# A change to a kernel

A Trainium2 kernel in raw Bass. Each change is traced through the code before it is run; then its result is given, and at the end why.

## The inputs

From the reference program:

~~~python
kernel_name = 'mk_flamingo_gated_d2_seqx_r4_a7a548'
~~~

The reference program's inputs, by name, type and shape:

~~~text
x: float32 [16, 256, 256]
ctx_1024: float32 [16, 256, 256]
g_xattn: float32 [2]
g_ffn: float32 [2]
L0_xattn_igate_w: float32 [8, 768]
L0_xattn_igate_b: float32 [8]
L0_xattn_fgate_w: float32 [8, 768]
L0_xattn_fgate_b: float32 [8]
L0_xattn_ln_scale: float32 [256]
L0_ffn_W_fc: float32 [1024, 256]
L0_ffn_b_fc: float32 [1024]
L0_ffn_A_fc: float32 [16, 256]
L0_ffn_B_fc: float32 [1024, 16]
L0_ffn_W_proj: float32 [256, 1024]
L0_ffn_b_proj: float32 [256]
L0_ffn_A_proj: float32 [16, 1024]
L0_ffn_B_proj: float32 [256, 16]
L1_xattn_Wq: float32 [256, 256]
L1_xattn_Wkv: float32 [256, 512]
L1_xattn_Wc: float32 [256, 256]
L1_ffn_router_w: float32 [256, 8]
L1_ffn_router_b: float32 [8]
L1_ffn_w1: float32 [8, 256, 512]
L1_ffn_b1: float32 [8, 512]
L1_ffn_w2: float32 [8, 512, 256]
L1_ffn_b2: float32 [8, 256]
L1_ffn_sw1: float32 [2, 256, 512]
L1_ffn_sb1: float32 [2, 512]
L1_ffn_sw2: float32 [2, 512, 256]
L1_ffn_sb2: float32 [2, 256]
~~~

## The kernel

This version passes the check below. Parts that the changes do not touch are left out, as marked.

~~~python
from contextlib import ExitStack
import numpy as np
import concourse.bass as bass
from concourse import mybir
from concourse.alu_op_type import AluOpType as ALU
F32 = mybir.dt.float32
F32R = mybir.dt.float32r
BF16 = mybir.dt.bfloat16
ACT = mybir.ActivationFunctionType
AX = mybir.AxisListType
RMAX = bass.bass_isa.ReduceOp.max
P = 128
# ... lines 13 to 21 left out
def after(engine, semaphore, value):
    if not isinstance(value, int) or value > 0:
        engine.wait_ge(semaphore, value)
# ... lines 25 to 37 left out
    def __init__(self, engine, semaphore, per, passed=None):
        self.engine, self.semaphore, self.per, self.passed = engine, semaphore, per, passed
# ... lines 40 to 49 left out
def pipeline(engine, count, order, parts, head=3):
# ... lines 51 to 63 left out
class Mlstm:
    B, S, D, H = 16, 256, 256, 8
    DH = D // H
    J = S // P
    LO = 32
    ROWS = LO + H
class FirstInputs:
    def __init__(self, nc, ctx, ctx_in, ctx_t, ln_scale, ln_s, m_dram):
        S, D, H, J = Mlstm.S, Mlstm.D, Mlstm.H, Mlstm.J
        sem = cleared_semaphores(nc, ctx, "ah_")
# ... lines 74 to 80 left out
    def load_inputs(self, sync):
        sync.dma_start(self.kt[:], self.ctx_t[:, :, 0:Mlstm.S]).then_inc(self.kt_loaded, 16)
# ... lines 83 to 86 left out
class LoraWeights:
    LATE = 2
    def __init__(self, nc, ctx, w_fc_t, rank):
        def sb(name, shape, dt=F32R):
            return ctx.enter_context(nc.sbuf_tensor("b_" + name, shape, dt))
        self.R, self.D, self.FF = rank, 256, w_fc_t.shape[2]
        self.KD, self.KF = self.D // P, self.FF // P
# ... lines 94 to 102 left out
    def hold_zt(self, nc, ctx):
        self.zt_hi, self.zt_lo = [ctx.enter_context(nc.sbuf_tensor(f"b_zt_{part}", [P, self.KD, 4 * P], F32R, side="right"))
                                  for part in ("hi", "lo")]
# ... lines 106 to 113 left out
class GateRows:
    HALVES = 2
    LAST = 2
    def __init__(self, nc, ctx, tok_all, ident, m_dram):
        B, S, H, J = Mlstm.B, Mlstm.S, Mlstm.H, Mlstm.J
        def sb(name, shape):
            return ctx.enter_context(nc.sbuf_tensor("ar_" + name, shape, F32))
        sem = cleared_semaphores(nc, ctx, "ar_")
        self.N = B * H // self.HALVES
        self.zero, self.f, self.gate_i = sb("zero", [P, S]), sb("f", [P, S]), sb("gate_i", [P, S])
        self.size, self.small = sb("size", [P, S]), sb("small", [P, S])
        self.cs, self.a, self.m, self.thr = sb("cs", [P, S]), sb("a", [P, S]), sb("m", [P, S]), sb("thr", [P, S])
        self.last_rows = sb("last_rows", [Mlstm.ROWS, self.LAST * S])
# ... lines 127 to 137 stand in the diff
            engine.wait_ge(self.placed[k + i], 64 * n)
    def sizes(self, dve, k):
        self.wait_placed(dve, k)
        f = self.part(self.f, k)
        dve.scalar_tensor_tensor(out=self.part(self.size, k), in0=f, scalar=-1.0, in1=f, op0=ALU.mult, op1=ALU.max).then_inc(self.size_done, 1)
    def logarithms(self, act, k):
        small = self.part(self.small, k)
        act.wait_ge(self.size_done, k + 1)
        act.activation(small, self.part(self.size, k), ACT.Exp, scale=-1.0).then_inc(self.exp_done, 1)
        act.wait_ge(self.exp_done, k + 1)
        act.activation(small, small, ACT.Ln, bias=1.0).then_inc(self.ln_done, 1)
    def scans(self, dve, k):
        step = Chain(dve, self.scan, 2)
        step.begin(k)
        f, small, log_f = self.part(self.f, k), self.part(self.small, k), self.part(self.size, k)
        cs, a, m = self.part(self.cs, k), self.part(self.a, k), self.part(self.m, k)
# ... lines 154 to 156 left out
        step(dve.tensor_tensor_scan(cs, log_f, self.part(self.zero, k), 0.0, ALU.add, ALU.add))
        dve.tensor_tensor(a, self.part(self.gate_i, k), cs, ALU.subtract).then_inc(self.a_done, 1)
        dve.wait_ge(self.a_done, k + 1)
        dve.tensor_tensor_scan(m, a, a, -3e38, ALU.max, ALU.max).then_inc(self.m_done, 1)
        dve.wait_ge(self.m_done, k + 1)
        dve.scalar_tensor_tensor(out=small, in0=cs, scalar=-1.0, in1=m, op0=ALU.mult, op1=ALU.subtract).then_inc(self.max_done, 1)
# ... lines 163 to 178 stand in the diff
        sync.dma_start(self.m_dram[b * k:b * (k + 1)].rearrange("b h s -> (b h) s"), self.part(self.m, k)).then_inc(self.m_kept[k], 16)
def phase_mlstm(nc, x_all, tanh_g, ident, half_neg, passed, kept, src, lora, ctx_in, ctx_t, gate_w, gate_b, ln_scale):
    B, S, H, J = Mlstm.B, Mlstm.S, Mlstm.H, Mlstm.J
    with ExitStack() as ctx:
        qt_all = ctx.enter_context(nc.sbuf_tensor("a_qt_all", [P, J, B * S], F32))
        m_dram = nc.dram_tensor("a_maxima", [B, H, S], F32, kind="Internal").ap()
        tok_all = ctx.enter_context(nc.sbuf_tensor("a_tok_all", [P, 2, J, B * H], F32))
        first = FirstInputs(nc, ctx, ctx_in, ctx_t, ln_scale, lora.ln_s, m_dram)
        rows = GateRows(nc, ctx, tok_all, ident, m_dram)
        mlstm_gates(nc, src, x_all, tanh_g, ident, half_neg, ctx_t, gate_w, gate_b, qt_all, rows, lora, first)
        lora.hold_zt(nc, kept)
        mlstm_heads(nc, x_all, tanh_g, ident, half_neg, ctx_in, ctx_t, qt_all, m_dram, tok_all, rows, lora, first)
def mlstm_gates(nc, src, x_all, tanh_g, ident, half_neg, ctx_t, gate_w, gate_b, qt_all, rows, lora, first):
    B, S, D, H, J, LO, ROWS = Mlstm.B, Mlstm.S, Mlstm.D, Mlstm.H, Mlstm.J, Mlstm.LO, Mlstm.ROWS
    T = 2 * J
    TOK = T * P
    STEPS = B // 2
    KR = 4
    R, G = lora.R, lora.G
    with ExitStack() as ctx:
        def sb(name, shape, dt=F32):
            return ctx.enter_context(nc.sbuf_tensor("ag_" + name, shape, dt))
        def bank(name, shape):
            return ctx.enter_context(nc.psum_tensor("ag_" + name, shape, F32))
        sem = cleared_semaphores(nc, ctx, "ag_")
        lora.hold_w2(nc, ctx)
        gate_raw = sb("gate_raw", [P, 4])
        wg_raw, wg = sb("wg_raw", [P, 6, 2 * H]), sb("wg", [P, 4, ROWS])
        gb = sb("gb", [ROWS, 1])
# ... lines 208 to 211 left out
        g_rows = sb("g_rows", [ROWS, (B - rows.LAST) * S])
# ... lines 213 to 218 left out
        g_ps = [bank(f"g{u}", [P, TOK]) for u in range(2)]
        tok_ps = bank("tok", [P, 2, J, rows.N])
# ... lines 221 to 223 left out
        x_loaded, kt_loaded = [sem(f"x_loaded{n}") for n in range(STEPS)], [sem(f"kt_loaded{u}") for u in range(KR)]
        w_loaded = [sem(f"w_loaded{i}") for i in range(2)]
        down_loaded, up_loaded, b_loaded, b2_scaled = sem("down_loaded"), sem("up_loaded"), sem("b_loaded"), sem("b2_scaled")
        padded, up_padded, down_hi_done, down_lo_done = sem("padded"), sem("up_padded"), sem("down_hi_done"), sem("down_lo_done")
        inverted, up_hi_done, up_lo_done = sem("inverted"), sem("up_hi_done"), sem("up_lo_done")
        amax_done, amax_wide_done, amax_turned, amax_all, prep, rounded = sem("amax_done"), sem("amax_wide_done"), sem("amax_turned"), sem("amax_all"), sem("prep"), sem("rounded")
        stats_done, mv_done, var_eps, rstd_done = sem("stats_done"), sem("mv_done"), sem("var_eps"), sem("rstd_done")
        z_done, tz_done, qt_done, gates_done, rows_done = sem("z_done"), sem("tz_done"), sem("qt_done"), sem("gates_done"), sem("rows_done")
# ... lines 232 to 244 stand in the diff
                sync.dma_start(x_all[:, T * n:T * n + T, :], xv[:, T * n:T * n + T, :]).then_inc(x_loaded[n], 16)
            def load_kt(n):
# ... lines 247 to 257 left out
            for n in range(3, STEPS):
                load_x(n)
                if n < KR:
                    load_kt(n)
            first.load_inputs(sync)
# ... lines 263 to 274 stand in the diff
                sync.wait_ge(rows.placed[k], 64 * (SCANNED, PLACED - SCANNED)[k])
        @block.gpsimd
        def _(pool):
            pool.memset(gb[:], 0.0).then_inc(built, 1)
# ... lines 279 to 285 left out
            pool.memset(lora.down[:].bitcast(F32), 0.0).then_inc(padded, 1)
# ... lines 287 to 292 left out
            for n in range(STEPS):
                rstds(n)
            pool.wait_ge(built, 2)
            pool.wait_ge(padded, 1)
            pool.wait_ge(filled, 3)
        @block.scalar
        def _(act):
# ... lines 300 to 304 left out
            act.dma_start(gb[0:H, :], gate_cols[H:2 * H, :]).then_inc(gb_loaded, 16)
            act.dma_start(gb[LO:ROWS, :], gate_cols[0:H, :]).then_inc(gb_loaded, 16)
# ... lines 307 to 310 left out
            def turn(n):
                for c in range(2):
                    act.wait_ge(tz_done, 2 * n + c + 1)
# ... lines 314 to 320 stand in the diff
                act.activation(lora.up[0:3 * G, cols], up_raw[:, cols], ACT.Identity, scale=inv2[0:3 * G, i:i + 1]).then_inc(up_hi_done, 1)
            act.wait_ge(up_loaded, 16)
            act.wait_ge(gb_loaded, 32)
            for n in range(STEPS):
                turn(n)
                gates(n)
                if n in (4, 6):
# ... lines 328 to 337 stand in the diff
            steps = [0]
            def chained(ins):
# ... lines 340 to 380 left out
            def split_down():
                dve.wait_ge(down_loaded, 16)
                dve.wait_ge(padded, 1)
                for c in range(lora.KD):
                    copies = lora.down[:, c, 0:3 * G].rearrange("p (g k r) -> p g k r", g=3, k=2)
                    row = down_raw[:, c:c + 1, :].broadcast_to([P, 3, R])
                    dve.tensor_copy(copies[:, :, 0, :], row).then_inc(down_hi_done, 1)
                    dve.wait_ge(down_hi_done, c + 1)
                    dve.tensor_tensor(copies[:, :, 1, :], row, copies[:, :, 0, :], ALU.subtract).then_inc(down_lo_done, 1)
# ... lines 390 to 394 left out
            def raise_lo(i):
                cols = slice(0, lora.FF) if i == 0 else slice(lora.FF, lora.FF + D)
# ... lines 397 to 408 left out
            for at, g in ((0, H), (LO, 0)):
                dve.tensor_copy(wg[:, 0:2, at:at + H], wg_raw[:, 0:2, g:g + H])
                ins = dve.tensor_tensor(wg[:, 2:4, at:at + H], wg_raw[:, 2:4, g:g + H], wg_raw[:, 4:6, g:g + H], ALU.add)
            ins.then_inc(ready, 1)
            for i in range(STEPS + 1):
                if i < STEPS:
# ... lines 415 to 426 left out
                if i == 5:
                    scales(1)
# ... lines 429 to 442 stand in the diff
            dve.wait_ge(up_padded, 1)
            dve.wait_ge(b2_scaled, 1)
        @block.tensor
        def _(pe):
            def turn(n):
                u = n % 2
                pe.wait_ge(z_done, T * n + T)
                after(pe, qt_done, 2 * (n - 1))
                for c in range(2):
                    for t in range(T):
                        mm = pe.transpose(tz[u][c][:, t * P:(t + 1) * P], z[u][:, t, c * P:(c + 1) * P], ident[:])
                    mm.then_inc(tz_done, 1)
# ... lines 455 to 458 left out
            def context_part(n):
                pe.wait_ge(kt_loaded[n % KR], 16 * (n // KR + 1))
                after(pe, rows_done, n - 1)
                for c in range(2):
                    pe.matmul(g_ps[n % 2][0:ROWS, :], wg[:, 2 + c, :], kt[n % KR][:, c, :], start=(c == 0), stop=False)
            def query_part(n):
                pe.wait_ge(qt_done, 2 * (n + 1))
                for c in range(2):
                    mm = pe.matmul(g_ps[n % 2][0:ROWS, :], wg[:, c, :], qt_all[:, c, n * TOK:(n + 1) * TOK], start=False, stop=(c == 1))
# ... lines 468 to 470 left out
            for n in range(STEPS):
                context_part(n)
                if n >= 1:
                    query_part(n - 1)
# ... lines 475 to 482 stand in the diff
    W = S + P
    R = 2
    QUAD = P // DH
# ... lines 486 to 491 left out
    PAIR = 2
    GROUPS = H * SLOT // P
    GH = H // GROUPS
    with ExitStack() as ctx:
        def sb(name, shape, dt=F32):
            return ctx.enter_context(nc.sbuf_tensor("a_" + name, shape, dt))
        sem = cleared_semaphores(nc, ctx, "a_")
# ... lines 499 to 517 left out
        hvt = [ctx.enter_context(nc.psum_tensor(f"a_hvt{i}", [P, 512], F32)) for i in range(2)]
        hv = hp[:].rearrange("p j (h d) -> p j h d", d=SLOT)
        tok_ps = hvt[0][:, S:2 * S].rearrange("p (k j r) -> p k j r", k=2, j=J)
# ... lines 521 to 526 left out
        ot_done, turned = sem("ot_done"), sem("turned")
# ... lines 528 to 532 left out
        b_zt_done, b_zt_hi_done, b_zt_lo_done = [sem(f"b_{k}") for k in ("zt_done", "zt_hi_done", "zt_lo_done")]
        b_stats, b_mv, b_rstd = sb("b_stats", [P, BT, 6]), sb("b_mv", [P, BT, 2]), sb("b_rstd", [P, BT])
        block = ctx.enter_context(nc.Block())
# ... lines 536 to 541 stand in the diff
                if n == 3:
                    rows.keep_maxima(sync, 1)
                if n == B // 2:
# ... lines 545 to 602 left out
        def _(act):
            def keep_outputs(n, g):
                u = n % R
                act.wait_ge(cv_done, n * H + GH * (g + 1))
                after(act, turned, n - 1)
                act.activation(ot[u][:, g, :], hvt[g % 2][:, 0:S], ACT.Copy).then_inc(ot_done, 1)
            def decays(n, h):
                u, k = n % MR, n * H + h
                after(act, c_done, k + 1 - DR)
                act.activation(decay[:, h % DR, 0:S], mb[u][:, h, :], ACT.Exp, scale=-1.0,
# ... lines 613 to 622 stand in the diff
                        keep_outputs(n - 1, 0)
                        keep_outputs(n - 1, 1)
                    if n > 0 and h == H - 2:
# ... lines 626 to 630 left out
                if n == 1:
                    rows.thresholds(act, 1)
# ... lines 633 to 639 left out
        def _(dve):
# ... lines 641 to 643 left out
            def weigh(n, h):
# ... lines 645 to 648 left out
                at, banks = slice(h, h + PAIR), slice(h % QUAD, h % QUAD + PAIR)
                dve.scalar_tensor_tensor(out=c_mat[:, at, :], in0=qk[:, banks, 0:W], scalar=SCALE, in1=decay[:, at, :],
                                         op0=ALU.mult, op1=ALU.mult).then_inc(c_done, PAIR)
            def normalise(n):
                post_step.begin(n)
                dve.wait_ge(turned, n + 1)
                thr = tok_all[:, 1, :, n * H:(n + 1) * H]
# ... lines 656 to 685 left out
            def one_more(n, half):
                if STATS_AT <= n < STATS_AT + BT:
                    (ffn_aggregate if half else ffn_stat)(n - STATS_AT)
                if Z_AT <= n < Z_AT + BT and half:
                    ffn_norm(n - Z_AT)
            for n in range(B):
# ... lines 692 to 697 stand in the diff
                if n >= 2:
                    h_stat(n - 2)
                one_more(n, 0)
                for h in range(QUAD, H, PAIR):
                    weigh(n, h)
# ... lines 703 to 709 stand in the diff
            for c in range(lora.KD):
                dve.wait_ge(b_zt_hi_done, c + 1)
# ... lines 712 to 717 left out
        def _(pe):
            def scores(n, c):
                u = n % R
                cols = slice(n * S, (n + 1) * S)
                for i in range(QUAD):
                    after(pe, c_done, n * H + QUAD * (c - 1) + i + 1)
                    rows = slice(DH * i, DH * (i + 1))
                    pe.matmul(qk[:, i, 0:S], kt[u][rows, c, 0:P], qt_all[rows, c, cols], start=True, stop=True)
                for i in range(QUAD):
                    rows = slice(DH * i, DH * (i + 1))
# ... lines 728 to 742 left out
            def turn_outputs(n):
# ... lines 744 to 748 left out
                mm.then_inc(turned, 1)
            for _ in range(WARM):
                pe.matmul(hp[:, 0, :], ident[:], x_all[:, 0:2, :].rearrange("p j d -> p (j d)"), start=True, stop=True)
# ... lines 752 to 757 stand in the diff
                scores(n, 1)
# ... lines 759 to 766 stand in the diff
                for g in range(GROUPS // 2):
                    values(n, g)
# ... lines 769 to 777 left out
class AttnInputs:
    J, S, D, H = 2, 256, 256, 16
    FIRST = 3
    HALF, PARTS = 64, 3
# ... lines 782 to 784 left out
    def __init__(self, nc, ctx, kept, t):
        def sb(name, shape, dt=F32):
            return ctx.enter_context(nc.sbuf_tensor("c_" + name, shape, dt, side="right"))
        J, S, D = self.J, self.S, self.D
# ... lines 789 to 795 left out
        self.q_split = {part: sb(f"q_{part}", [P, 2, S], F32R) for part in ("hi", "lo")}
        self.k_split = {part: sb(f"k_{part}", [P, 2, S], F32R) for part in ("hi", "lo")}
        self.q_placed, self.k_placed, self.minus_placed = [kept.enter_context(nc.semaphore(f"c_{k}_placed0")) for k in ("q", "k", "minus")]
    def place(self, queue, split, parts, part, dst, placed):
        for r in range(self.PARTS):
            for k in range(2):
                if parts[r] == part:
                    row = self.HALF * k + r
                    queue.dma_start(dst[row:row + self.K3 - r:self.PARTS, :, :].bitcast(F32),
                                    split[part][:, k, :].bitcast(F32)).then_inc(placed, 16)
    def place_minus(self, queue, dst, placed):
        for k in range(2):
            row = self.HALF * k + self.K3
            queue.dma_start(dst[row:row + 2, :, :].bitcast(F32), self.minus[:]).then_inc(placed, 16)
def phase_lora_ffn(nc, x_all, tanh_g, ident, half_neg, passed, lora, attn):
    D, FF, G, WIDE = lora.D, lora.FF, lora.G, lora.WIDE
    T = 4
    TOK = T * P
    CHUNKS = x_all.shape[1] // T
    KD, KF = D // P, FF // P
# ... lines 816 to 818 left out
    LAST = T - 1
    HT = lora.late_hn.shape[1]
    with ExitStack() as ctx:
        def sb(name, shape, dt=F32):
            return ctx.enter_context(nc.sbuf_tensor("b_" + name, shape, dt))
        def bank(name, shape):
            return ctx.enter_context(nc.psum_tensor("b_" + name, shape, F32))
        sem = cleared_semaphores(nc, ctx, "b_")
# ... lines 827 to 839 left out
        turned = bank("turned", [P, TOK])
# ... lines 841 to 845 left out
        padded, sums_done, low2_kept = sem("padded"), sem("sums_done"), sem("low2_kept")
        low2_turned, low2_hi_done, low2_lo_done = sem("low2_turned"), sem("low2_hi_done"), sem("low2_lo_done")
        hid_done, gelu_full = sem("hid_done"), sem("gelu_full")
        gelu_hi = sem("gelu_hi")
# ... lines 850 to 862 left out
        S = attn.S
# ... lines 864 to 869 left out
        def _(sync):
            sync.dma_start(attn.c_raw[0][:], attn.ctx_t[:, :, 0:attn.S]).then_inc(c_loaded[0], 16)
            for k, part in enumerate(attn.parts):
                sync.dma_start(w_raw[:, :, D * k:D * (k + 1)], part).then_inc(w_loaded, 16)
# ... lines 874 to 886 left out
        def _(act):
            def split_zt(n, some=range(KD)):
                for c in some:
                    act.wait_ge(zt_done, n * KD + c + 1)
                    act.activation(zt_hi[:, c, :], turned[:], ACT.Copy).then_inc(zt_hi_done, 1)
# ... lines 892 to 899 left out
            def gelu(n, m):
                act.wait_ge(hid_done, n * KF + m + 1)
                act.wait_ge(gelu_lo, n * KF + m + 1)
                act.activation(g_full[:, m % GR, :], hid[m % HR][:], ACT.Gelu,
                               bias=b1[:, m:m + 1]).then_inc(gelu_full, 1)
                act.activation(g_hi[:, m, :], hid[m % HR][:], ACT.Gelu,
                               bias=b1[:, m:m + 1]).then_inc(gelu_hi, 1)
# ... lines 907 to 1248 left out
class RoutedRows:
    TILES = 4
    E, KD, FF = 8, 2, 512
    def __init__(self, nc, ctx, router_w, w1_in):
        def sb(name, shape, dt=F32R):
            return ctx.enter_context(nc.sbuf_tensor("d_" + name, shape, dt))
# ... lines 1255 to 1258 left out
def phase_attention(nc, x_all, ident, half_neg, attn, routed):
    B, S, D, H = 16, 256, 256, 16
    DH = D // H
    J = S // P
# ... lines 1263 to 1265 left out
    OSLOT = 32
    QUAD = P // OSLOT
    QUADS = H // QUAD
    R = 3
# ... lines 1270 to 1274 left out
    PLACED = 16 * 2 * PARTS
    with ExitStack() as ctx:
        def sb(name, shape, dt=F32):
            return ctx.enter_context(nc.sbuf_tensor("c_" + name, shape, dt))
        sem = cleared_semaphores(nc, ctx, "c_")
# ... lines 1280 to 1293 left out
        def pb(name, shape):
            return ctx.enter_context(nc.psum_tensor("c_" + name, shape, F32))
# ... lines 1296 to 1331 left out
        def _(sync):
# ... lines 1333 to 1347 left out
            def place_maxima(n):
                sync.wait_ge(m_row_done, n + 1)
                for k in range(2):
                    row = HALF * k + K3
# ... lines 1352 to 1479 left out
        def _(dve):
# ... lines 1481 to 1514 left out
            def divide(n, half):
# ... lines 1516 to 1518 left out
                turned = even_bank(n)[:].rearrange("p j (h r) -> p j h r", r=OSLOT)
# ... lines 1520 to 1758 left out
def moe_sizes(x_all, router_w, w2_in):
    class S:
        D, E, NE, FF = 256, router_w.shape[2], w2_in.shape[0], w2_in.shape[2] * P
        TILES = x_all.shape[1]
        T = 2
        TOK = T * P
        CHUNKS = TILES // T
        KD, KF = D // P, FF // P
        TOP = 2
        ROWS = (TILES + T) * P
        PAIR_TILES = TOP * TILES // T + E - 1
# ... lines 1770 to 1774 left out
def phase_moe(nc, x_all, tanh_g, ident, half_neg, passed, routed, router_w, router_b, w1_in, b1_in, w2_in, b2_in, out):
    S = moe_sizes(x_all, router_w, w2_in)
    z_rows = nc.dram_tensor("d_z_rows", [(S.E + 1) * S.ROWS, S.D], F32, kind="Internal").ap()
    y_rows = nc.dram_tensor("d_y_rows", [S.PAIR_TILES * S.TOK, S.D], F32, kind="Internal").ap()
    zt_kept = nc.dram_tensor("d_zt_kept", [S.CHUNKS, P, 2, S.KD * S.TOK], F32, kind="Internal").ap()
    with ExitStack() as ctx:
        def sb(name, shape, dt=F32):
            return ctx.enter_context(nc.sbuf_tensor("d_" + name, shape, dt))
        sem = cleared_semaphores(nc, ctx, "d_")
        class M:
# ... lines 1785 to 1787 left out
            tiles_at = sb("tiles_at", [1, 2, S.PAIR_TILES], mybir.dt.int32)
# ... lines 1789 to 1795 left out
            z_in = [sb(f"z_in{u}", [P, S.T, S.D]) for u in range(2)]
# ... lines 1797 to 1804 left out
            banks = [ctx.enter_context(nc.psum_tensor(f"d_bank{i}", [P, 512], F32)) for i in range(8)]
            z_in_loaded = [sem(f"z_in_loaded{u}") for u in range(2)]
            e_loaded = [sem(f"e_loaded{u}") for u in range(2)]
        route = moe_route(nc, S, M, ctx, sem, x_all, tanh_g, ident, half_neg, routed, w1_in, router_b, b1_in, w2_in, b2_in, z_rows, zt_kept)
# ... lines 1809 to 1836 left out
def moe_route(nc, S, M, ctx, sem_of, x_all, tanh_g, ident, half_neg, routed, w1_in, router_b, b1_in, w2_in, b2_in, z_rows, zt_kept):
    E, NE, KD, KF, FF, D, T, TOK, TOP = S.E, S.NE, S.KD, S.KF, S.FF, S.D, S.T, S.TOK, S.TOP
    TILES, CHUNKS = S.TILES, S.CHUNKS
# ... lines 1840 to 1845 left out
    GT = 4 * T
# ... lines 1847 to 1851 left out
    def sb(name, shape, dt=F32):
        return ctx.enter_context(nc.sbuf_tensor("dr_" + name, shape, dt))
    def sem(name):
        return sem_of("r_" + name)
# ... lines 1856 to 1876 left out
    both = [sb(f"both{u}", [P, GT + 1, E], BF16) for u in range(2)]
    row, row_k = sb("row", [P, GT, E]), sb("row_k", [P, GT, TOP, E])
# ... lines 1879 to 1892 left out
    with nc.sbuf_tensor("dr_z", [P, TILES - routed.TILES, D], F32) as z:
# ... lines 1894 to 1906 left out
    route, ranked = sem("route"), sem("ranked")
    hid_done, gelu_hi, gelu_full, gelu_lo = sem("hid_done"), sem("gelu_hi"), sem("gelu_full"), sem("gelu_lo")
    y_done, x_added = sem("y_done"), sem("x_added")
    scattered = [sem(f"scattered{i}") for i in range(2)]
    zt_stored, zt_loaded = [sem(f"zt_stored{u}") for u in range(ZR)], [sem(f"zt_loaded{u}") for u in range(2)]
    weights_loaded = [sem(f"weights_loaded{i}") for i in range(len(LOADED))]
    split_hi, first_hi, split_lo, tables_done = sem("split_hi"), sem("first_hi"), sem("split_lo"), sem("tables_done")
    padded, zeros_set = sem("padded"), sem("zeros_set")
# ... lines 1915 to 1918 left out
    def on_sync(sync):
        for dst, src in ((b1[:], b1_in), (rb[:], router_b.partition_broadcast(P))):
            sync.dma_start(dst, src).then_inc(small_loaded, 16)
        sync.dma_start(w2_raw, w2_in[E]).then_inc(shared_loaded, 16)
        sync.wait_ge(pool_ready, 1)
        for at in (0, S.BIAS_LO):
            sync.dma_start(b_raw2[at:at + NE, :], b2_in).then_inc(bias_loaded, 16)
# ... lines 1926 to 1930 left out
        def keep(r):
            sync.wait_ge(zt_lo_done, r + 1)
            for k, part in enumerate((zt_hi, zt_lo)):
                sync.dma_start(zt_kept[r, :, k], part[r % ZR][:].rearrange("p c t -> p (c t)").bitcast(F32)).then_inc(zt_stored[r % ZR], 16)
# ... lines 1935 to 1939 left out
        def clear_rows(some):
            sync.wait_ge(zeros_set, 1)
            sync.wait_ge(pads_done, 2)
            for e in some:
                row = sync.value_load(pad_i[:, e:e + 1], min_val=0, max_val=(E + 1) * S.ROWS - TOK)
                sync.dma_start(z_rows[bass.ds(row, TOK), :].rearrange("(t p) d -> p t d", p=P), zeros[:]).then_inc(padded, 16)
# ... lines 1946 to 1958 left out
                load_expert(LOAD_AT.index(h))
        sync.wait_ge(tables_done, 1)
# ... lines 1961 to 1966 stand in the diff
        def rstds(q):
            pool.wait_ge(mv_done, PT * (q + 1))
# ... lines 1969 to 1971 left out
        def scatter(i):
            group, place = i // GT, i % GT
            if place == 0:
                pool.wait_ge(pos_done, group + 1)
            apart = 5 * place // 2 if group == GROUPS - 1 else place
            pool.wait_ge(gelu_hi, KF * (2 * group + 3) + apart)
            for k in range(TOP):
                at = TOP * i + k
                pool.indirect_dma_start(z_rows, bass.IndirectOffsetOnAxis(ap=pos_i[:, at:at + 1], axis=0), z_tile(i),
                                        None).then_inc(scattered[2 * i // TILES], 16)
# ... lines 1982 to 1991 left out
        pool.iota(M.count[:], pattern=[[S.ROWS, E]], base=0, channel_multiplier=0, allow_small_or_imprecise_dtypes=True)
        pool.iota(base[:], pattern=[[S.ROWS, E + 1]], base=0, channel_multiplier=0, allow_small_or_imprecise_dtypes=True)
# ... lines 1994 to 1998 left out
        for h in range(CHUNKS):
            if PT * (h + 3) < TILES:
                rstds(h + 3)
# ... lines 2002 to 2014 stand in the diff
            after(act, zt_stored[r % ZR], 32 * (r // ZR))
            after(act, gates_done, r - ZR + 1)
            if ZR <= r < ZR + DIRECT:
                act.wait_ge(hid_done, KF * (r - ZR + 1))
            act.activation(zt_hi[r % ZR][:], zt_ps[r % 2][:], ACT.Copy).then_inc(zt_hi_done, 1)
        def hidden(n, m):
# ... lines 2021 to 2024 left out
            act.activation(g_full[:, m % GR, :], hid_bank(n, m)[:, 0:TOK], ACT.Gelu, bias=b1[:, E, m:m + 1]).then_inc(gelu_full, 1)
            act.activation(g_hi[n % 2][:, m, :], hid_bank(n, m)[:, 0:TOK], ACT.Gelu, bias=b1[:, E, m:m + 1]).then_inc(gelu_hi, 1)
# ... lines 2027 to 2042 left out
        turn(0)
        turn(1)
# ... lines 2045 to 2066 left out
    def on_vector(dve, turn_experts, own_experts):
# ... lines 2068 to 2082 left out
        def turn(r):
            dve.wait_ge(zt_hi_done, r + 1)
            dve.tensor_tensor(zt_lo[r % ZR][:], zt_ps[r % 2][:], zt_hi[r % ZR][:], ALU.subtract).then_inc(zt_lo_done, 1)
        def hidden(n, m):
            dve.wait_ge(gelu_hi, n * KF + m + 1)
# ... lines 2088 to 2114 left out
        def rank(g):
# ... lines 2116 to 2123 left out
            dve.tensor_copy(pos_i[:, TOP * GT * g:TOP * GT * (g + 1)], here.rearrange("p t k -> p (t k)")).then_inc(pos_done, 1)
# ... lines 2125 to 2188 left out
        for done in (stats_done, mv_done, z_done):
# ... lines 2190 to 2250 left out
    def on_tensor(pe, turn_experts):
        def turn(r):
            pe.wait_ge(z_done, T * (r + 1))
            after(pe, zt_lo_done, r - 1)
            for t in range(T):
                for c in range(KD):
                    mm = pe.transpose(zt_ps[r % 2][:, c, t * P:(t + 1) * P], z_tile(T * r + t)[:, c * P:(c + 1) * P], ident[:])
            mm.then_inc(zt_done, 1)
# ... lines 2259 to 2362 left out
    stage.small_loaded, stage.scattered, stage.split_lo, stage.tables_done = small_loaded, scattered, split_lo, tables_done
    stage.gelu_lo, stage.y_done, stage.x_added, stage.exp_done, stage.den, stage.diff = gelu_lo, y_done, x_added, exp_done, den, diff
    return stage
def moe_experts(nc, S, M, ctx, sem_of, route, ident, passed, w1_in, w2_in, z_rows, y_rows, zt_kept):
    E, KD, KF, FF, D, T, TOK = S.E, S.KD, S.KF, S.FF, S.D, S.T, S.TOK
    HR, AHEAD = 4, 2
    ORDER = (("load_w", 3), ("begin", 1), ("split_w", 2), ("load", 4), ("turn_in", 2), ("first", 1), ("second", 0))
    def sem(name):
        return sem_of("e_" + name)
    def one(name, shape, dt=F32):
        return ctx.enter_context(nc.sbuf_tensor(f"de_{name}", shape, dt))
    def sb(name, shape, dt=F32):
        return [one(f"{name}{u}", shape, dt) for u in range(2)]
    z, w_raw, w_hi, w_lo, bias = M.z_in, M.e_raw, M.e_hi, M.e_lo, M.e_bias
# ... lines 2377 to 2390 left out
    own_done, hid_done, gelu_full, gelu_hi, gelu_lo = sem("own_done"), sem("hid_done"), sem("gelu_full"), sem("gelu_hi"), sem("gelu_lo")
# ... lines 2392 to 2407 left out
    def turn_pe(pe, i=0, u=0):
        after(pe, zt_lo_done, i - 1)
        if prepared(i):
            pe.wait_ge(M.z_in_loaded[u], 16)
# ... lines 2412 to 2417 left out
    def pick_bias(dve, i, u):
        after(dve, y_done, i - 1)
        dve.tensor_scalar(own[u][:], M.ones[:], M.own[:, bass.ds(i, 1)], None, ALU.mult).then_inc(own_done, 1)
# ... lines 2421 to 2423 left out
    def on_sync(sync):
        def load_w(i, u):
            if prepared(i):
                return
            if isinstance(i, int) and i < 2 * AHEAD:
                sync.wait_ge(route.split_lo, E)
            after(sync, w_lo_done, i - 3)
            e = sync.value_load(M.tiles_at[:, 0, bass.ds(i, 1)], min_val=0, max_val=E - 1)
            sync.dma_start(w_raw[u][:], w1_in[bass.ds(e, 1)].rearrange("e p f -> p (e f)")).then_inc(w_loaded[u], 16)
# ... lines 2433 to 2435 left out
        def store(i, u):
            if isinstance(i, int) and i == LAST_TILE - 1:
                sync.wait_ge(hid_done, KF * LAST_TILE)
                for n in (1, 2):
# ... lines 2440 to 2447 stand in the diff
        pipeline(sync, S.PAIR_TILES, ORDER, {"load_w": load_w, "second": store})
    def on_gpsimd(pool):
        def split_w(i, u):
# ... lines 2451 to 2454 left out
            pool.tensor_copy(bias[u][:], w_raw[u][:, KD * FF:KD * FF + KF]).then_inc(w_hi_done, 1)
            pool.tensor_copy(w_hi[u][:], w_raw[u][:, 0:KD * FF]).then_inc(w_hi_done, 1)
        def load(i, u):
# ... lines 2458 to 2460 left out
            row = pool.value_load(M.tiles_at[:, 1, bass.ds(i, 1)], min_val=0, max_val=(E + 1) * S.ROWS - TOK)
            pool.dma_start(z[u][:], z_rows[bass.ds(row, TOK), :].rearrange("(t p) d -> p t d", p=P)).then_inc(z_loaded[u], 16)
        pipeline(pool, S.PAIR_TILES, ORDER, {"split_w": split_w, "load": load})
    def on_scalar(act):
# ... lines 2465 to 2467 left out
        def gelu(i, u, m):
            act.wait_ge(hid_done, KF * i + m + 1)
            after(act, gelu_lo, KF * (i - 1) + m + 1)
            if m == 0:
                if prepared(i):
                    act.wait_ge(route.gelu_lo, KF * S.CHUNKS)
                    act.wait_ge(route.y_done, S.CHUNKS - 1 + i)
                after(act, y_done, i - 1)
            act.activation(g_full[:, m, :], hid[m][:, 0:TOK], ACT.Gelu, bias=bias[u][:, m:m + 1]).then_inc(gelu_full, 1)
            act.activation(g_hi[u][:, m, :], hid[m][:, 0:TOK], ACT.Gelu, bias=bias[u][:, m:m + 1]).then_inc(gelu_hi, 1)
# ... lines 2478 to 2486 left out
    def on_vector(dve):
# ... lines 2488 to 2495 left out
        def low_part(i, u, m):
            dve.wait_ge(gelu_hi, KF * i + m + 1)
# ... lines 2498 to 2518 left out
    def on_tensor(pe):
# ... lines 2520 to 2529 left out
        def begin(i, u):
            pe.wait_ge(zt_lo_done, i + 1)
            if prepared(i):
                pe.wait_ge(route.split_lo, E)
# ... lines 2534 to 2539 left out
        def second(i, u):
            e = pe.value_load(M.tiles_at[:, 0, bass.ds(i, 1)], min_val=0, max_val=E - 1)
            if prepared(i):
                pe.wait_ge(route.split_lo, E + 2)
                pe.wait_ge(route.x_added, S.CHUNKS - 1 + i)
# ... lines 2545 to 2562 left out
def moe_combine(nc, S, M, sem_of, route, experts, x_all, tanh_g, zt_kept, y_rows, out):
    E, NE, KD, KF, FF, D, T, TOK, TOP = S.E, S.NE, S.KD, S.KF, S.FF, S.D, S.T, S.TOK, S.TOP
# ... lines 2565 to 2568 left out
    def sem(name):
        return sem_of("c_" + name)
# ... lines 2571 to 2573 left out
    rows = [M.w2_lo[:, u].bitcast(F32) for u in range(RR)]
# ... lines 2575 to 2578 left out
    hid_done, gelu_hi, gelu_full, gelu_lo = sem("hid_done"), sem("gelu_hi"), sem("gelu_full"), sem("gelu_lo")
# ... lines 2580 to 2600 left out
    def on_gpsimd(pool):
        for u in range(2):
            pool.wait_ge(experts.stored[u], 16 * ((S.PAIR_TILES + 1 - u) // 2))
# ... lines 2604 to 2610 stand in the diff
    def on_scalar(act):
        act.wait_ge(experts.gelu_lo, KF * S.PAIR_TILES)
        act.wait_ge(experts.y_done, S.PAIR_TILES)
        for n in range(CHUNKS):
            for m in range(KF):
# ... lines 2616 to 2619 left out
                act.activation(g_full[:, m % GR, :], hid[m % HR][:, 0:TOK], ACT.Gelu, bias=b1[:, NE - 1, m:m + 1]).then_inc(gelu_full, 1)
                act.activation(g_hi[n % 2][:, m, :], hid[m % HR][:, 0:TOK], ACT.Gelu, bias=b1[:, NE - 1, m:m + 1]).then_inc(gelu_hi, 1)
    def on_vector(dve):
        chain = Chain(dve, prob_done, 4)
        chain.begin(0)
        def probabilities():
            second = M.prob[:, :, 1:2].rearrange("p t a -> p (t a)")
            first = M.prob[:, :, 0:1].rearrange("p t a -> p (t a)")
            dve.wait_ge(route.exp_done, 1)
            chain(dve.tensor_scalar(route.diff[:], route.den[:], 1.0, None, ALU.add))
            chain(dve.reciprocal(route.diff[:], route.diff[:]))
            chain(dve.tensor_scalar(first, route.diff[:], tanh_g[:, 3:4], None, ALU.mult))
            chain(dve.tensor_tensor(second, first, route.den[:], ALU.mult))
        def hidden(n):
            for m in range(KF):
                dve.wait_ge(gelu_hi, n * KF + m + 1)
                dve.wait_ge(gelu_full, n * KF + m + 1)
                dve.tensor_tensor(g_lo[n % 2][:, m, :], g_full[:, m % GR, :], g_hi[n % 2][:, m, :], ALU.subtract).then_inc(gelu_lo, 1)
        def weigh(n):
            dve.wait_ge(gathered[n % RR], 16 * T * TOP * (n // RR + 1))
            for k in range(TOP):
                if k > 0:
                    dve.wait_ge(weighed, T * (TOP * n + k))
# ... lines 2643 to 2646 left out
        def outputs(n):
            dve.wait_ge(weighed, T * TOP * (n + 1))
# ... lines 2649 to 2711 left out
def flamingo_kernel(nc, t, out, phases="ABCD"):
    with ExitStack() as ctx:
        x_all = ctx.enter_context(nc.sbuf_tensor("x_all", [P, 32, 256], F32))
        tanh_g = ctx.enter_context(nc.sbuf_tensor("tanh_g", [P, 4], F32))
        ident = ctx.enter_context(nc.sbuf_tensor("ident", [P, P], F32))
        half_neg = ctx.enter_context(nc.sbuf_tensor("half_neg", [P, 8], F32))
# ... lines 2718 to 2777 left out
~~~

## The check

Each version is built for the chip and then run in the instruction-level simulator with its race detector on. The run must end, and the outputs must be finite and agree with the reference within bounds. A version can fail by a data race, a semaphore race, a deadlock, NaN or inf, wrong values, a read of memory that it has not written, or a refusal by the build. The simulator fills memory that was never written with NaN and refuses most reads of bytes that still belong to an earlier tile. The race detector takes semaphore waits and drains, with what follows from them, as order. Queue order serves between TensorE's matmuls and transposes, except in the row-tile case below; on another engine it does not order a compute instruction's write after an earlier compute instruction's read, whatever the distance. It also counts as data races, when nothing orders them, two engines on one PSUM bank and 32-partition quadrant, reads included; two matmuls from different row tiles of one tiling mode into one bank and quadrant; and two Pool instructions in which different Q7 cores both read or both write the same 16 partitions, the cores being counted from each operand's start partition. A wait on an engine's compute instruction covers its earlier compute instructions. Most reads of SBUF or PSUM bytes last written under another tensor's name are refused, padding included.

## Change 1, to the kernel above

~~~diff
--- before.py
+++ after.py
@@ -127,11 +127,20 @@
         self.placed = [sem(f"placed{k}") for k in range(3)]
         self.zero_set, self.size_done, self.exp_done, self.ln_done = sem("zero_set"), sem("size_done"), sem("exp_done"), sem("ln_done")
         self.scan, self.a_done, self.m_done, self.max_done = sem("scan"), sem("a_done"), sem("m_done"), sem("max_done")
-        self.thr_done, self.turned, self.tok_done = sem("thr_done"), sem("turned"), sem("tok_done")
+        self.thr_done = sem("thr_done")
+        self.turned, self.tok_done = [sem(f"turned{i}") for i in range(2)], [sem(f"tok_done{i}") for i in range(2)]
         self.m_kept = [sem(f"m_kept{k}") for k in range(self.HALVES)]
         self.tok_all, self.ident, self.m_dram = tok_all, ident, m_dram
     def part(self, tile, k):
         return tile[self.N * k:self.N * (k + 1), :]
+    def place(self, queue, n, source, placed):
+        H, S, LO = Mlstm.H, Mlstm.S, Mlstm.LO
+        for at, dst in ((0, self.f), (LO, self.gate_i)):
+            for b in range(2):
+                row = H * (2 * n + b)
+                queue.dma_start(dst[row:row + H, :], source[at:at + H, b * S:(b + 1) * S]).then_inc(placed, 16)
+    def place_last(self, queue):
+        self.place(queue, Mlstm.B // 2 - 1, self.last_rows[:], self.placed[2])
     def wait_placed(self, engine, k):
         steps = ((4,), (3, 1))[k]
         for i, n in enumerate(steps):
@@ -163,16 +172,16 @@
     def thresholds(self, act, k):
         act.wait_ge(self.max_done, k + 1)
         act.activation(self.part(self.thr, k), self.part(self.small, k), ACT.Exp).then_inc(self.thr_done, 1)
-    def turn(self, pe, k, out):
+    def turn(self, pe, i, k, out):
         corner = self.ident[self.N * k:self.N * (k + 1), self.N * k:self.N * (k + 1)]
-        for i, (rows, done) in enumerate(((self.a, self.a_done), (self.thr, self.thr_done))):
-            pe.wait_ge(done, k + 1)
-            for j in range(Mlstm.J):
-                mm = pe.transpose(out[:, i, j, :], self.part(rows, k)[:, j * P:(j + 1) * P], corner)
-        mm.then_inc(self.turned, 1)
-    def keep_turned(self, dve, k, out):
-        dve.wait_ge(self.turned, k + 1)
-        dve.tensor_copy(self.tok_all[:, :, :, self.N * k:self.N * (k + 1)], out).then_inc(self.tok_done, 1)
+        rows, done = ((self.a, self.a_done), (self.thr, self.thr_done))[i]
+        pe.wait_ge(done, k + 1)
+        for j in range(Mlstm.J):
+            mm = pe.transpose(out[:, j, :], self.part(rows, k)[:, j * P:(j + 1) * P], corner)
+        mm.then_inc(self.turned[i], 1)
+    def keep_turned(self, dve, i, k, out):
+        dve.wait_ge(self.turned[i], k + 1)
+        dve.tensor_copy(self.tok_all[:, i, :, self.N * k:self.N * (k + 1)], out).then_inc(self.tok_done[i], 1)
     def keep_maxima(self, sync, k):
         b = Mlstm.B // self.HALVES
         sync.wait_ge(self.m_done, k + 1)
@@ -232,13 +241,10 @@
         block = ctx.enter_context(nc.Block())
         xv = src.x.rearrange("b (j p) d -> p (b j) d", p=P)
         SCANNED, PLACED = STEPS // 2, STEPS - 1
-        def gate_rows(n, some):
-            return g_rows[some, n * TOK:(n + 1) * TOK] if n < PLACED else rows.last_rows[some, :]
-        def place_rows(queue, n, at, dst):
-            placed = rows.placed[0 if n < SCANNED else 1 if n < PLACED else 2]
-            for b in range(2):
-                row = H * (2 * n + b)
-                queue.dma_start(dst[row:row + H, :], gate_rows(n, slice(at, at + H))[:, b * S:(b + 1) * S]).then_inc(placed, 16)
+        def gate_rows(n):
+            return g_rows[:, n * TOK:(n + 1) * TOK] if n < PLACED else rows.last_rows[:]
+        def place_rows(queue, n):
+            rows.place(queue, n, gate_rows(n), rows.placed[0 if n < SCANNED else 1])
         @block.sync
         def _(sync):
             def load_x(n):
@@ -263,12 +269,10 @@
             for n in range(STEPS):
                 if n + KR < STEPS:
                     load_kt(n + KR)
-                sync.wait_ge(rows_done, n + 1)
-                place_rows(sync, n, 0, rows.f)
                 if n < PLACED:
-                    place_rows(sync, n, LO, rows.gate_i)
-                if n == STEPS - 2:
-                    rows.keep_maxima(sync, 0)
+                    sync.wait_ge(rows_done, n + 1)
+                    place_rows(sync, n)
+            rows.keep_maxima(sync, 0)
             sync.wait_ge(rows.m_kept[0], 16)
             first.load_maxima(sync)
             for k in range(2):
@@ -314,7 +318,7 @@
                     act.activation(qt_all[:, c, n * TOK:(n + 1) * TOK], tz[n % 2][c][:], ACT.Copy).then_inc(qt_done, 1)
             def gates(n):
                 act.wait_ge(gates_done, n + 1)
-                act.activation(gate_rows(n, slice(0, ROWS)), g_ps[n % 2][0:ROWS, :], ACT.Identity, bias=gb[:]).then_inc(rows_done, 1)
+                act.activation(gate_rows(n), g_ps[n % 2][0:ROWS, :], ACT.Identity, bias=gb[:]).then_inc(rows_done, 1)
             def raise_hi(i):
                 cols = slice(0, lora.FF) if i == 0 else slice(lora.FF, lora.FF + D)
                 act.wait_ge(inverted, i + 1)
@@ -328,10 +332,7 @@
                     raise_hi(0 if n == 4 else 1)
                 if n == 5:
                     rows.logarithms(act, 0)
-                if n == 6:
-                    rows.thresholds(act, 0)
             act.wait_ge(rows_done, STEPS)
-            place_rows(act, STEPS - 1, LO, rows.gate_i)
             act.wait_ge(b_loaded, 32)
         @block.vector
         def _(dve):
@@ -429,14 +430,13 @@
                     scale_by_tanh()
                 if i == 6:
                     rows.sizes(dve, 0)
-                if i == 7:
+                if i == STEPS:
                     rows.scans(dve, 0)
-                if i == STEPS:
                     quantise(1)
+                    rows.keep_turned(dve, 0, 0, tok_ps[:, 0])
                     raise_lo(0)
                     raise_lo(1)
-                    rows.keep_turned(dve, 0, tok_ps[:])
-            dve.wait_ge(rows.tok_done, 1)
+            dve.wait_ge(rows.tok_done[0], 1)
             dve.wait_ge(rounded, 2)
             dve.wait_ge(down_lo_done, lora.KD + 1)
             dve.wait_ge(up_lo_done, 2)
@@ -475,8 +475,8 @@
                 if n in (1, 4):
                     turn_amax(0 if n == 1 else 1)
                 turn(n)
-            rows.turn(pe, 0, tok_ps)
             query_part(STEPS - 1)
+            rows.turn(pe, 0, 0, tok_ps[:, 0])
 def mlstm_heads(nc, x_all, tanh_g, ident, half_neg, ctx_in, ctx_t, qt_all, m_dram, tok_all, rows, lora, first):
     B, S, D, H, DH, J = Mlstm.B, Mlstm.S, Mlstm.D, Mlstm.H, Mlstm.DH, Mlstm.J
     SCALE = float(DH) ** -0.5
@@ -536,6 +536,7 @@
         cv = ctx_in.rearrange("b (j p) d -> b p j d", p=P)
         @block.sync
         def _(sync):
+            rows.place_last(sync)
             for n in range(1, B):
                 u = n % R
                 after(sync, decay_done, 2 * (n + 1 - MR) * H)
@@ -613,10 +614,11 @@
                                bias=tok_all[:, 0, 0, k:k + 1]).then_inc(decay_done, 1)
                 act.activation(decay[:, h % DR, S:W], mb_late[u][:, h, :], ACT.Exp, scale=-1.0,
                                bias=tok_all[:, 0, 1, k:k + 1]).then_inc(decay_done, 1)
+            rows.thresholds(act, 0)
             for n in range(B):
                 act.wait_ge(masked, 2 * (n + 1))
                 if n == B // 2:
-                    act.wait_ge(rows.tok_done, 2)
+                    act.wait_ge(rows.tok_done[0], 2)
                 for h in range(H):
                     decays(n, h)
                     if n > 0 and h == H // 2 - 1:
@@ -692,6 +694,7 @@
                 for h in range(0, QUAD, PAIR):
                     weigh(n, h)
                 if n == 0:
+                    rows.keep_turned(dve, 1, 0, tok_ps[:, 1])
                     rows.sizes(dve, 1)
                 if n == 1:
                     rows.scans(dve, 1)
@@ -703,7 +706,8 @@
                 if n >= 2:
                     h_norm(n - 2)
                 if n == 2:
-                    rows.keep_turned(dve, 1, tok_ps)
+                    for i in (1, 0):
+                        rows.keep_turned(dve, i, 1, tok_ps[:, i])
                 if n >= 1:
                     normalise(n - 1)
                 one_more(n, 1)
@@ -752,6 +756,9 @@
             for n in range(B):
                 pe.wait_ge(kt_loaded[n % R], 16 * (n // R + 1))
                 scores(n, 0)
+                if n == 0:
+                    rows.turn(pe, 1, 0, tok_ps[:, 1])
+                    pe.wait_ge(rows.tok_done[1], 1)
                 if n > 0:
                     for g in range(GROUPS // 2, GROUPS):
                         values(n - 1, g)
@@ -759,8 +766,10 @@
                 if n > 0:
                     turn_outputs(n - 1)
                 if n == 2:
-                    rows.turn(pe, 1, tok_ps)
-                    pe.wait_ge(rows.tok_done, 2)
+                    for i in range(2):
+                        rows.turn(pe, i, 1, tok_ps[:, i])
+                    for i in range(2):
+                        pe.wait_ge(rows.tok_done[i], 2)
                 if n == 0:
                     pe.wait_ge(built, 2 * R)
                 pe.wait_ge(va_done, n + 1)
@@ -1961,6 +1970,12 @@
         for u in range(2):
             e = sync.value_load(M.tiles_at[:, 0, u:u + 1], min_val=0, max_val=E - 1)
             sync.dma_start(M.e_raw[u][:], w1_in[bass.ds(e, 1)].rearrange("e p f -> p (e f)")).then_inc(M.e_loaded[u], 16)
+        at = [sync.value_load(M.tiles_at[:, 1, u:u + 1], min_val=0, max_val=(E + 1) * S.ROWS - TOK) for u in range(2)]
+        sync.wait_ge(padded, 16 * (E + 1))
+        for half in range(2):
+            sync.wait_ge(scattered[half], 16 * TILES * TOP // 2)
+        for u in range(2):
+            sync.dma_start(M.z_in[u][:], z_rows[bass.ds(at[u], TOK), :].rearrange("(t p) d -> p t d", p=P)).then_inc(M.z_in_loaded[u], 16)
         for u in range(ZR):
             sync.wait_ge(zt_stored[u], 32 * ((CHUNKS - 1 - u) // ZR + 1))
     def on_gpsimd(pool):
@@ -2002,13 +2017,6 @@
             if h >= 2 and PT * (h - 2) < TILES:
                 for i in range(PT * (h - 2), PT * (h - 1)):
                     scatter(i)
-        pool.wait_ge(padded, 16 * (E + 1))
-        for half in range(2):
-            pool.wait_ge(scattered[half], 16 * TILES * TOP // 2)
-        pool.wait_ge(tables_done, 1)
-        for u in range(2):
-            row = pool.value_load(M.tiles_at[:, 1, u:u + 1], min_val=0, max_val=(E + 1) * S.ROWS - TOK)
-            pool.dma_start(M.z_in[u][:], z_rows[bass.ds(row, TOK), :].rearrange("(t p) d -> p t d", p=P)).then_inc(M.z_in_loaded[u], 16)
     def on_scalar(act, turn_experts):
         def turn(r):
             act.wait_ge(zt_done, r + 1)
@@ -2440,8 +2448,8 @@
                     load_kept(n)
             sync.wait_ge(y_copied, i + 1)
             sync.dma_start(y_rows[bass.ds(i * TOK, TOK), :].rearrange("(t p) d -> p t d", p=P), ys[u][:]).then_inc(stored[u], 16)
-        for half in range(2):
-            sync.wait_ge(route.scattered[half], 16 * S.TILES * S.TOP // 2)
+        for u in range(2):
+            sync.wait_ge(M.z_in_loaded[u], 16)
         sync.dma_start(s1_raw[:], w1_in[S.NE - 1, :, 0:KD * FF].rearrange("p (c f) -> p c f", c=KD)).then_inc(last_loaded, 16)
         sync.dma_start(s2_raw[:], w2_in[S.NE - 1]).then_inc(last_loaded, 16)
         load_kept(0)
@@ -2604,7 +2612,7 @@
         for n in range(CHUNKS):
             after(pool, weighed, T * TOP * (n - RR + 1))
             for t in range(T):
-                after(pool, gelu_hi, KF * (n - 1) + (KF // T) * t + 1)
+                after(pool, gelu_hi, KF * n + (KF // T) * t - 1)
                 for k in range(TOP):
                     pool.indirect_dma_start(rows[n % RR][:, t * TOP + k, :], None, y_rows,
                                             bass.IndirectOffsetOnAxis(ap=M.pos[:, T * n + t, k:k + 1], axis=0)).then_inc(gathered[n % RR], 16)
~~~

### Trace

1. Hunks in order.
- GateRows: `turned` and `tok_done` become two-element lists; `place` and `place_last` are added.
- `turn` / `keep_turned` take an index i and handle one of `a` (0) or `thr` (1).
- Gates block, sync: `gate_rows(n)`, `place_rows(queue, n)`; step 7 is no longer placed here; `keep_maxima(sync, 0)` moves behind the loop.
- Gates block, scalar: `thresholds(act, 0)` and the last placement leave.
- Gates block, vector: `scans(dve, 0)` moves from i == 7 to i == 8; only `keep_turned(dve, 0, 0, ...)` remains.
- Gates block, PE: the turn of `a` only, after `query_part(STEPS - 1)`.
- Heads block: `place_last` on sync, `thresholds(act, 0)` on scalar, turn of `thr` part 0 at n == 0, both turns at n == 2, vector copies in order (1, 0).
- MoE route: the `z_in` loads and their waits move from pool to sync.
- MoE experts, sync: the `scattered` waits become `z_in_loaded` waits.
- Combine, pool: the gather pacing count changes.

2. Placement counts. `place` issues 2 destinations x 2 batches = 4 DMAs, 64 per step. STEPS = 8, SCANNED = 4, PLACED = 7. `placed[0]` gets steps 0..3 = 256, `placed[1]` gets steps 4..6 = 192, `placed[2]` gets step 7 = 64. `wait_placed` uses ((4,), (3, 1)): 256 for k = 0, then 192 and 64. The sync tail waits `64 * (4, 3)`, so `g_rows` has no DMA pending at its release. The counts agree.

3. Shapes. `gate_rows(7)` is `last_rows[:]`, [40, 512]. Step 6 takes columns 3072..3583 of a 14*256 = 3584 wide `g_rows`. Source rows 0:8 and 32:40, columns b*256..; destination rows 8*(2n+b), for n = 7 rows 112..127. In bounds.

4. Who orders `place_last` after the scalar write of `last_rows`? The scalar engine ends the gates block with `act.wait_ge(rows_done, STEPS)`, and the DMA is issued in the next Block. `last_rows` belongs to `phase_mlstm`'s stack, so it is alive. The readers, `sizes(dve, 1)` and later `scans(dve, 1)`, pass `placed[2] >= 64`. Full increments mean landed data per the Trainium skill's DMA page. Closed.

5. Gates-block cycle? Vector at i = 6 runs `sizes(0)` on `placed[0] >= 256`; scalar at n = 5 waits for that, as before. Vector at i = 8 scans and raises `a_done` to 1. PE finishes `query_part(7)`, which needs `qt_done >= 16` from scalar turn(7), then waits `a_done >= 1`. Vector waits `turned[0] >= 1` after `quantise(1)`. Sync waits `m_done >= 1` after its loop, with nothing left in that loop that the scan needs. Nobody in the block needs `max_done` or `thr_done` any more. No cycle shows in the printed lines.

6. Token bank in gates: `tok_ps[:, 0]` is [P, J, 64], and `turn` writes `out[:, j, :]`. The copy destination `tok_all[:, 0, :, 0:64]` is [P, 2, 64]. Vector reads only after the PE increment on the last transpose. `dve.wait_ge(rows.tok_done[0], 1)` ends the block, so the bias `tok_all[:, 0, ...]` of batches 0..7 is ready.

7. Heads, n = 0. Scalar first runs `thresholds(act, 0)`: `max_done >= 1` was reached by the gates scan. PE runs `scores(0, 0)`, then the `thr` turn on `thr_done >= 1`, then waits `tok_done[1] >= 1`. Vector runs weigh(0, 0) and weigh(0, 2), needing only the first quad's scores and decays, then `keep_turned(dve, 1, 0, ...)`. Is there a cycle through `sizes(dve, 1)`? It follows the copy and waits on DMAs sync issued first, with no wait in front. The scalar logarithm of part 1 depends on that vector work, whose only new source is PE behind `thr_done`, raised at the start of the scalar stream. No cycle.

8. Bank at n = 0: `tok_ps` is columns 256..511 of `hvt[0]`. The printed warm-up writes `hp` and the scores write `qk`. Scalar reads `hvt` only behind `cv_done` of values, which PE issues after its `tok_done[1]` wait. PE writes and vector read of this bank are separated by `turned[1]` and `tok_done[1]`. Operand check: the source is `thr` partitions 0..63 with `ident[0:64, 0:64]`, the same corner form used for `a`.

9. Is `tok_all[:, 1]` ordered for `normalise(0)` on the same vector engine? The Trainium skill's Vector page warns that DRAIN does not make a same-engine read-after-write safe. `normalise` has `dve.wait_ge(turned, n + 1)`; that increment comes from PE after `pe.wait_ge(rows.tok_done[1], 1)`. The copy is therefore ordered before. For n >= 8 the same path passes `tok_done[1] >= 2`.

10. n = 2: PE writes the i = 0 part, then the i = 1 part, into one bank. Would vector reading part 0 collide with PE writing part 1? The Trainium skill's PSUM page makes bank x quadrant the unit. Vector takes i = 1 first: `turned[1] >= 2` comes from the last PE transpose, so both PE writes are over. Then `turned[0] >= 2` already holds. PE waits both `tok_done[i] >= 2` before the following values. Semaphore totals: `turned[0]`, `turned[1]`, `tok_done[0]` and `tok_done[1]` each reach 2. Scalar at n = 8 needs only `tok_done[0] >= 2`, since its biases read index 0 only.

11. MoE, sync. `tables_done >= 1` is waited before the `e_raw` loads, so reading `tiles_at[:, 1, u]` is covered. `padded >= 16*9 = 144` counts sync's own clears; each `scattered[half]` reaches 16*32*2/2 = 512 exactly. Scatter's last gate is `gelu_hi >= 4*9 + 17 = 53` of 64, taking KF = 4 and four groups, so it does not need the expert turns. Sync's earlier stores and weight loads are already issued. No cycle shows.

12. Pool lost its waits, yet experts' `load` reads `z_rows` for i >= 2 by pool DMA. What orders it after scatters and clears? Its gate stands in lines 2458 to 2460, which are left out. Reusing `z[u]`, which is `M.z_in[u]`, requires the PE turn of tile i-2. That turn has `pe.wait_ge(M.z_in_loaded[u], 16)`, met by a sync DMA issued after both `scattered` waits and `padded`. Any wait protecting the buffer thus carries the scatters, the clears and `tables_done`.

13. The experts' sync stream then loads `s1_raw` / `s2_raw`, formerly after `scattered`. If they lie over the scattered z tiles, the order still holds: the same sync stream waited `scattered` in the route part, and `z_in_loaded >= 16` implies it too. Both semaphores stop at 16, so no ambiguity.

14. Combine pacing: KF = 4, T = 2 turns 4n + 2t - 3 into 4n + 2t - 1. n = 0: -1 and 1; n = 1: 3 and 5; n = 15: 59 and 61, below the total of 64. Chunk n's second gather now needs the first Gelu of chunk n. Can that Gelu need weigh(n)? By the printed rings it needs `gelu_lo` of earlier items and a free `g_hi[n % 2]`, thus chunks up to n-1. The vector loop order is left out; a hang needs weigh(n) placed ahead of hidden(n-1), which no printed line shows. The wait is stricter than before, so it opens no race.

15. Weighing. No fault follows from the printed lines. The riskiest new access is the pool's `z_rows` read without its own scatter wait, closed by `pe.wait_ge(M.z_in_loaded[u], 16)` through the reuse of `z[u]`; next is the shared `hvt[0]` bank, closed by the (1, 0) copy order. The remaining doubt is a hang through the gather pacing. The forecast is a pass.

Verdict before the run: it passes the check (chance of passing: 83 in 100).

### Result

The version passed the check. It also gave the right result on a Trainium2 chip.

## Why change 1 passed

A near version failed with a data race:

~~~text
PsumBankConflict: PSUM bank conflict (core 0): DVE READ(a_hvt0) and the earlier PE WRITE(a_hvt0) both use PSUM bank 6, partitions 0-31, and nothing orders them: the earlier instruction is PE instruction #204 and engine DVE is only synchronized with PE instructions through #202.
Prior Instruction I-2424 :  PE Matmult out=[dt.float32@a_hvt0_set+448:[[512, 128], [1, 64]]] in=[dt.float32@ident_set+8256:[[128, 64], [1, 64]], dt.float32@ar_thr_set+16512:[[256, 64], [1, 128]]] start_tensor_calc=True stop_tensor_calc=True is_transpose=True tile_size=(64, 128) tile_position=(64, 0)  update:S[ar_turned1]++1
[cut]
~~~

From that version to this one:

~~~diff
--- before.py
+++ after.py
@@ -707,5 +707,5 @@
                     h_norm(n - 2)
                 if n == 2:
-                    for i in range(2):
+                    for i in (1, 0):
                         rows.keep_turned(dve, i, 1, tok_ps[:, i])
                 if n >= 1:
~~~

The tightest place is the `n == 2` token exchange in the heads block. PE runs `rows.turn(pe, i, 1, tok_ps[:, i])` for i = 0, then i = 1. Both write the token half of `hvt[0]`, which is one PSUM bank. The only PE wait between the two is the one on `thr_done` inside `turn`, which does not hold PE back for a vector copy. `turned[0]` therefore says only that the `a` transposes are finished.

The kernel copies in the order `for i in (1, 0):`. The first copy waits for `turned[1]` to reach 2, and that increment sits on the last of the four transposes. No PE write to the bank is then pending for either copy. Afterwards PE waits for both `tok_done[i]` at 2 before it uses the bank again.

The near version has `for i in range(2):`, so its first copy needs only `turned[0]`. Its message shows DVE synchronized through PE #202 while #204 writes `a_hvt0`. Offset 448 is 256 + 128 + 64, the second `thr` transpose, and it carries `S[ar_turned1]++1`. The DVE read is likely the i = 0 copy, since its instruction is cut.

The columns of the two parts are disjoint. The deciding rule is that two engines on one bank and 32-partition quadrant must be ordered. It comes from the stated check, the message and the Trainium skill's PSUM page, which measures such collisions on trn2 even at disjoint columns. The near version on a chip: not run.

The trace in hindsight. Step 10 decided it: it names the bank x quadrant unit and closes on "Vector takes i = 1 first", with "`turned[1] >= 2` comes from the last PE transpose". Step 15 ranked this bank second, behind the pool's `z_rows` read.

Steps 11, 12 and 14 rested partly on left-out lines: where the row clears are issued, the gate in `load`, and the combine rings and vector loop. Recounted with KF = 4, the last scatter gate is 36 + 17 = 53 of 64, and the last gather waits are 59 and 61. The pass settles, for the simulator, that the new pacing does not hang and that no race is reported on `z_rows`. The chip run shows a right result there, not the absence of every race.

To carry over. When one PE-to-vector hand-over through a PSUM bank is split into two semaphores, check that the first read waits for the last PE write into that bank, or that a PE wait holds the later write back for the first read, even where the two parts use different columns.
